# A change to a kernel

A Trainium2 kernel in raw Bass. Each change is traced through the code before it is run; then its result is given, and at the end why.

## The kernel

This version passes the check below. Parts that the changes do not touch are left out, as marked.

~~~python
from contextlib import ExitStack
import concourse.bass as bass
from concourse import mybir
F32 = mybir.dt.float32
F32R = mybir.dt.float32r
ALU = mybir.AluOpType
ACT = mybir.ActivationFunctionType
AX = mybir.AxisListType
def metaformer_kernel(nc, x, x_col, w_d, w_u, w_r, w_l, router_w, router_b, expert_w, expert_b, out):
    HP, P, G, W, BG = out.shape
    B, C, H = G * BG, P // 2, 2 * HP
    E = expert_w.shape[0]
# ... lines 13 to 15 left out
    REG = B * W
    NV, NH = BG * WP, HP * BG
    CH = 4
    NC = REG // CH
    TN = 128
# ... lines 21 to 26 stand in the diff
        def sb(name, shape, dt=F32):
            return ctx.enter_context(nc.sbuf_tensor(name, shape, dt))
        def sem(name):
            return ctx.enter_context(nc.semaphore(name))
        act_buf = sb("act_buf", [P, HP * REG])
        rows = act_buf[:, :].rearrange("p (h g n) -> p h g n", h=H, g=G)
        cols = act_buf[:, :].rearrange("p (j g w b) -> p j g w b", j=HP, g=G, w=W)
        x_in = sb("x_in", [P, 2, CH, NC])
        COLS = 5
# ... lines 36 to 42 stand in the diff
        tok = parts[:, :].rearrange("p (s l n) -> p s l n", s=2, l=2)
        NSM = NG * E
        scratch = sb("scratch", [P, 2 * E * P + 6 * NSM])
        raw_w = scratch[:, 0:2 * nwv].rearrange("p (k s m) -> p k s m", k=2, s=SH)
        new_row = scratch[:, 0:2 * 2 * G * NV].rearrange("p (a q g n) -> p a q g n", a=2, q=2, g=G)
# ... lines 48 to 59 stand in the diff
        kbuf = sb("kbuf", [P, G, HP, BG])
        sq = sb("sq", [P, 2, NC])
        lnv = sb("lnv", [P, 2, NC])
# ... lines 63 to 69 stand in the diff
        rank_w = sb("rank_w", [P, NG, E])
# ... lines 71 to 77 stand in the diff
        CONV = [0, 1]
# ... lines 79 to 88 stand in the diff
        SEQ = 2 * TILES
        QUAD = 4
# ... lines 91 to 96 stand in the diff
        def stage(slot, p):
            return gated[stage_of(TILES * slot + p)]
# ... lines 99 to 104 stand in the diff
        SMN = 17
        GAP_STEP = 8
# ... lines 107 to 113 stand in the diff
        s_wcol = sem("s_wcol")
        s_eraw = sem("s_eraw")
        s_x = [[sem(f"s_x{slot}{g}") for g in range(G)] for slot in range(2)]
        s_id0 = sem("s_id0")
# ... lines 118 to 122 left out
        s_em = sem("s_em")
# ... lines 124 to 137 left out
        s_new = [sem(f"s_new{g}") for g in range(G)]
        s_trv = sem("s_trv")
        s_tra = sem("s_tra")
        s_k = [sem(f"s_k{g}") for g in range(G)]
# ... lines 142 to 156 stand in the diff
        s_g = sem("s_g")
        s_ga = sem("s_ga")
        s_ps = sem("s_ps")
        s_y = sem("s_y")
# ... lines 161 to 163 left out
        def halves(slot):
            return x_in[:, slot].rearrange("p (g a) n -> p g (a n)", g=G)
        @block.sync
        def _(sp):
# ... lines 168 to 175 left out
            for q in range(2):
                half = slice(q * C, (q + 1) * C)
                sp.dma_start(ew[half, 0:E * C].rearrange("p (e c) -> p e c", e=E),
                              expert_w.rearrange("e d c -> d e c")).then_inc(s_eraw, 16)
                sp.dma_start(ew[half, E * C:], router_w).then_inc(s_eraw, 16)
            sp.dma_start(eb[:, 0:E * C],
                          expert_b.rearrange("(o e) c -> o (e c)", o=1).broadcast_to([P, E * C])).then_inc(s_eraw, 16)
            sp.dma_start(eb[:, E * C:], router_b.rearrange("(o e) -> o e", o=1).broadcast_to([P, E])).then_inc(s_eraw, 16)
            with sp.Fori(1, HP // 2) as i:
# ... lines 185 to 187 left out
            def load_columns(k, slot):
                sp.dma_start(x_in[:, slot].rearrange("p c n -> p (c n)")[:, 0:COLS * REG * HP // W], x_col[k]).then_inc(s_xc[slot], 16)
# ... lines 190 to 192 left out
            with sp.Fori(1, NBLK // 2) as i:
# ... lines 194 to 197 left out
            def store(j):
                sp.wait_ge(s_o, 2 + GROUPS * (j + 1))
                for g in range(G):
                    sp.dma_start(out[j, :, g], cols[:, j, g]).then_inc(s_out, 16)
# ... lines 202 to 205 left out
        def _(pool):
            nc.gpsimd.memset(ident[:, :], 0.0).then_inc(s_id0, 1)
            pool.wait_ge(s_id0, 1)
            nc.gpsimd.affine_select(out=ident[:, :], in_=ident[:, :], compare_op=ALU.not_equal, fill=1.0,
                                    base=0, pattern=[[-1, P]], channel_multiplier=1).then_inc(s_id, 1)
            zero = eps_c[:, 2:3]
            def split_x(slot, c, n, b):
                m = n - FRONT
                src = x_in[:, slot, c]
                pool.wait_ge(s_d, n - 1)
                nc.gpsimd.tensor_tensor(x_parts[:, b, 0], src, zero.to_broadcast([P, NC]), ALU.add).then_inc(s_xp, 1)
                pool.wait_ge(s_xp, 2 * m + 1)
                nc.gpsimd.tensor_tensor(x_parts[:, b, 1], src, x_parts[:, b, 0].bitcast(F32), ALU.subtract).then_inc(s_xp, 1)
# ... lines 219 to 222 left out
            with pool.Fori(1, HP // 2) as i:
# ... lines 224 to 227 left out
            def copy_back(u, i, slot, w):
                for g in range(G):
                    pool.wait_ge(s_k[g], u + 1)
                    nc.gpsimd.tensor_tensor(cols[:, :, g, w], kbuf[:, g], x_blk[:, slot, i, g], ALU.add).then_inc(s_cb[g], 1)
# ... lines 232 to 237 left out
            with pool.Fori(1, NBLK // 2 - 1) as k:
# ... lines 239 to 242 left out
            for g in range(G):
                t = cols[:, :, g, 0]
                nc.gpsimd.tensor_tensor(t, t, x_blk[:, 1, COLS - 1, g], ALU.add).then_inc(s_cb[g], 1)
            def pair_sums(j, slot, p):
                pool.wait_ge(s_g, TILES * j + p + 1)
                if p in ACT_TILES:
# ... lines 249 to 260 stand in the diff
            nc.scalar.preload_act_table_set("natural_log_exp_and_others")
            def square(n, b):
                act.wait_ge(s_d, n + 1)
                for dst in (sq_parts[:, b, 0], sq[:, b]):
                    act.activation(dst, banks[CEN[b]][:, 0:NC], ACT.Square).then_inc(s_sqa, 1)
            def inv_std(n, b):
                act.wait_ge(s_v, n + 1)
                act.wait_ge(s_xn, n + 1)
                act.activation(lnv[:, b], banks[VAR[b]][:, 0:NC], ACT.Ln, bias=eps_c[:, 0:1]).then_inc(s_ln, 1)
                act.wait_ge(s_ln, n + 1)
                act.activation(rstd[:, b], lnv[:, b], ACT.Exp, scale=-0.5).then_inc(s_r, 1)
            def first_rows(g):
                act.wait_ge(s_row0, 2 * (g + 1))
                act.activation(carry[:, 0, g], rows[:, 0, g], ACT.Copy).then_inc(s_h[g], 1)
            act.wait_ge(s_cst, NCST)
            act.wait_ge(s_wd, 16)
            act.activation(vw[:, 0, 0], raw_w[:, 0], ACT.Copy).then_inc(s_wh, 1)
            def square_front(k):
                act.wait_ge(s_d, k + 1)
                act.activation(early[:, 0, k % 4], banks[CEN0[k % 4]][:, 0:NC], ACT.Square).then_inc(s_sq, 1)
            def inv_std_front(k):
# ... lines 282 to 284 left out
                act.activation(early[:, 1, k % 4], banks[VAR0[k % 2]][:, 0:NC], ACT.Ln, bias=eps_c[:, 0:1]).then_inc(s_ln, 1)
                act.wait_ge(s_ln, k + 1)
                act.activation(early[:, 2, k % 4], early[:, 1, k % 4], ACT.Exp, scale=-0.5).then_inc(s_r, 1)
# ... lines 288 to 297 left out
            def down_round(t, g):
                act.wait_ge(s_new[g], t)
                act.activation(carry[:, 0, g], rows[:, t, g], ACT.Copy).then_inc(s_h[g], 1)
# ... lines 301 to 310 left out
            act.activation(vw[:, 1, 0], raw_w[:, 1], ACT.Copy).then_inc(s_wh, 1)
            with act.Fori(1, (HP - 2) // 2) as i:
# ... lines 313 to 317 left out
            def round_row(t, par, q):
                for g in range(G):
                    act.wait_ge(s_new[g], t)
                    act.activation(carry[:, 0, g], new_row[:, par, q, g], ACT.Copy).then_inc(s_h[g], 1)
            def move_cross(j, par):
                for g in range(G):
                    for q in range(2):
                        dst = cols[q * C:(q + 1) * C, j, g].rearrange("p (w a) b -> p w a b", a=2)[:, :, 1 - q]
                        src = new_row[(1 - q) * C:(2 - q) * C, par, q, g].rearrange("p (w b) -> p w b", b=BG)
                        act.activation(dst, src, ACT.Copy).then_inc(s_tra, 1)
# ... lines 328 to 330 left out
            with act.Fori(0, (HP - 2) // 2) as i:
# ... lines 332 to 339 left out
            move_cross(0, 0)
            def copy_back(u, w):
                for g in range(G):
                    act.wait_ge(s_k[g], u + 1)
# ... lines 344 to 366 stand in the diff
            def gate_odd(j, slot, p):
                n = TILES * j + p
                act.wait_ge(s_sm, SMN * (j + 1))
                if later(n - stage_age(slot, p) + 1):
                    act.wait_ge(s_y, n - stage_age(slot, p) + 1)
                act.wait_ge(s_p, n + 1)
                for e in range(E):
# ... lines 374 to 418 stand in the diff
            nc.vector.memset(lnv[:, 0, 0:1], 0.0).then_inc(s_o, 2)
            nc.vector.memset(lnv[:, 0, 1:2], 0.0).then_inc(s_tra, 1)
            for g in range(G):
                nc.vector.memset(lnv[:, 1, g:g + 1], 0.0).then_inc(s_cb[g], 1)
            for q in range(2):
                for a in range(2):
                    nc.vector.memset(mean_w[q * C:(q + 1) * C, a * C:(a + 1) * C],
                                     1.0 / C if a == q else 0.0).then_inc(s_cst, 1)
            for e in range(E):
                nc.vector.memset(rank_w[:, :, e], float(E - e)).then_inc(s_cst, 1)
            nc.vector.memset(eps_c[:, 0:1], 1.0e-6).then_inc(s_cst, 1)
            nc.vector.memset(eps_c[:, 1:2], 1.0e-5).then_inc(s_cst, 1)
            nc.vector.memset(eps_c[:, 2:3], 0.0).then_inc(s_cst, 1)
            dve.wait_ge(s_id, 1)
            dve.wait_ge(s_cst, 4)
            nc.vector.tensor_tensor(center_w[:, :], ident[:, :], mean_w[:, :], ALU.subtract).then_inc(s_cst, 1)
            dve.wait_ge(s_cst, NCST)
            nc.vector.tensor_copy(mean_r[:, :], mean_w[:, :]).then_inc(s_cr, 1)
            nc.vector.tensor_copy(center_r[:, :], center_w[:, :]).then_inc(s_cr, 1)
            def low_weights(k):
                dve.wait_ge(s_wh, k + 1)
                nc.vector.tensor_tensor(vw[:, k, 1], raw_w[:, k], vw[:, k, 0].bitcast(F32), ALU.subtract).then_inc(s_wv, 1)
            def normalise_row(n, j, c, q, centred, inv):
                g, a = c // 2, c % 2
                half = slice(q * C, (q + 1) * C)
                dve.wait_ge(s_r, n + 1)
                return nc.vector.tensor_tensor(rows[a * C:(a + 1) * C, 2 * j + q, g], centred[half], inv[half], ALU.mult)
            def normalise_rows(n, b, j, c):
                for q in range(2):
                    last = normalise_row(n, j, c, q, banks[CEN[b]][:, 0:NC], rstd[:, b])
                last.then_inc(s_xn, 1)
            def normalise_front(k, q):
                return normalise_row(k, k // CH, k % CH, q, banks[CEN0[k % 4]][:, 0:NC], early[:, 2, k % 4])
            low_weights(0)
            for g in range(G):
# ... lines 454 to 456 left out
                nc.vector.tensor_tensor(carry[:, 1, g], rows[:, 0, g], carry[:, 0, g].bitcast(F32),
                                        ALU.subtract).then_inc(s_l[g], 1)
# ... lines 459 to 463 left out
            def down_step(t, g, between):
                row = rows[:, t, g]
                dve.wait_ge(s_mm[g], t)
                nc.vector.scalar_tensor_tensor(row, banks[CONV[g]][:, 0:NV], 0.0, row, ALU.max, ALU.add).then_inc(s_new[g], 1)
                between()
                dve.wait_ge(s_h[g], t + 1)
                nc.vector.tensor_tensor(carry[:, 1, g], row, carry[:, 0, g].bitcast(F32), ALU.subtract).then_inc(s_l[g], 1)
            def down_pair(i, norm=(0, 1, 2, 3), finish=(0, 1, 2, 3)):
                for m in range(CH):
                    def between():
                        if m in norm:
                            dve.wait_ge(s_sqa, 2 * (CH * i + m + 1))
                            nc.vector.tensor_tensor(sq_parts[:, m % 2, 1], sq[:, m % 2],
                                                    sq_parts[:, m % 2, 0].bitcast(F32), ALU.subtract).then_inc(s_sqb, 1)
# ... lines 478 to 482 left out
                    elif isinstance(i, int) and i == 0:
# ... lines 484 to 486 left out
            down_pair(1)
            low_weights(1)
            dve.wait_ge(s_cmean, 1)
            dve.wait_ge(s_eraw, 6 * 16)
# ... lines 491 to 509 stand in the diff
            down_pair(HP - 2, (0, 1), (0, 1, 2))
            for g in range(G):
                down_step(H - 1, g, lambda: None)
            def up_step(t, h, par, q):
                for g in range(G):
                    dve.wait_ge(s_mm[g], t)
                    nc.vector.scalar_tensor_tensor(new_row[:, par, q, g], banks[CONV[g]][:, 0:NV], 0.0, rows[:, h, g],
                                                   ALU.max, ALU.add).then_inc(s_new[g], 1)
                    dve.wait_ge(s_h[g], t + 1)
                    nc.vector.tensor_tensor(carry[:, 1, g], new_row[:, par, q, g],
                                            carry[:, 0, g].bitcast(F32), ALU.subtract).then_inc(s_l[g], 1)
            def move_same(j, par):
                for g in range(G):
                    for q in range(2):
                        half = slice(q * C, (q + 1) * C)
                        dst = cols[half, j, g].rearrange("p (w a) b -> p w a b", a=2)[:, :, q]
                        src = new_row[half, par, q, g].rearrange("p (w b) -> p w b", b=BG)
                        nc.vector.tensor_copy(dst, src).then_inc(s_trv, 1)
# ... lines 528 to 533 left out
            with dve.Fori(0, (HP - 2) // 2) as i:
# ... lines 535 to 554 left out
            for g in range(G):
                nc.vector.tensor_copy(kbuf[:, g], cols[:, :, g, 0]).then_inc(s_k[g], 1)
            def col_step(u, w):
                for g in range(G):
                    dve.wait_ge(s_hm[g], u)
                    dve.wait_ge(s_cb[g], u)
                    nc.vector.scalar_tensor_tensor(kbuf[:, g], banks[CONV[g]][:, 0:NH].rearrange("p (j b) -> p j b", j=HP), 0.0,
                                                   cols[:, :, g, w], ALU.max, ALU.add).then_inc(s_k[g], 1)
            with dve.Fori(1, W) as u:
                col_step(u, u)
            with dve.Fori(W, 2 * W - 2) as u:
                w = u * -1 + (2 * W - 2)
# ... lines 567 to 582 stand in the diff
            gap, ex, inv = (best[:, k] for k in range(3))
            work = banks[LOG][:, 0:2 * NSM].rearrange("p (k n e) -> p k n e", k=2, e=E)
            small = banks[LOG][:, 2 * NSM:2 * NSM + 3 * NG].rearrange("p (k n) -> p k n", k=3)
            m1, idx, den = (small[:, k] for k in range(3))
# ... lines 587 to 593 stand in the diff
                    lambda: v.tensor_reduce(idx, hit, AX.X, ALU.max),
                    lambda: v.tensor_tensor(first, rank_w[:, :, :], spread(idx), ALU.is_equal),
                    lambda: v.scalar_tensor_tensor(work[:, 1], first, -BIG, work[:, 0], ALU.mult, ALU.add),
                    lambda: v.tensor_reduce(gap, work[:, 1], AX.X, ALU.max),
                    lambda: v.tensor_tensor(work[:, 1], work[:, 1], spread(gap), ALU.subtract),
                    lambda: v.scalar_tensor_tensor(hit, work[:, 1], 0.0, rank_w[:, :, :], ALU.is_equal, ALU.mult),
                    lambda: v.tensor_reduce(idx, hit, AX.X, ALU.max),
                    lambda: v.tensor_tensor(work[:, 0], rank_w[:, :, :], spread(idx), ALU.is_equal),
                    lambda: v.tensor_scalar(den, ex, 1.0, None, ALU.add),
                    lambda: v.reciprocal(inv, den),
                    lambda: v.tensor_tensor(work[:, 1], work[:, 0], spread(ex), ALU.mult),
                    lambda: v.tensor_tensor(work[:, 0], work[:, 1], first, ALU.add),
                    lambda: v.tensor_tensor(gate[slot], work[:, 0], spread(inv), ALU.mult),
                ]
            def softmax(j, slot, at):
                steps = softmax_steps(j, slot)
# ... lines 610 to 616 stand in the diff
                            dve.wait_ge(s_sm, SMN * j + k)
                        steps[k]().then_inc(s_sm, 1)
            def gate_tile(j, slot, p):
                n = TILES * j + p
                if p == 0:
                    dve.wait_ge(s_sm, SMN * (j + 1))
                if later(n - stage_age(slot, p) + 1):
                    dve.wait_ge(s_y, n - stage_age(slot, p) + 1)
                dve.wait_ge(s_p, n + 1)
                qs = 1 if p in ACT_TILES else 2
                src = twin[(TILES * slot + p) % 2][:, 0:qs].rearrange("p q (e c) -> p q e c", e=E)
                scl = gate[slot][:, 2 * p:2 * p + qs].unsqueeze(3).to_broadcast([P, qs, E, C])
                dst = stage(slot, p)[:, :, 0:qs * C].rearrange("p e (q c) -> p q e c", q=qs)
                nc.vector.tensor_tensor(dst, src, scl, ALU.mult).then_inc(s_g, 1)
            def add_out(j, g):
                lo, hi = g * QUAD, min((g + 1) * QUAD, TILES)
                width, off = (QUAD * TN, 0) if hi < TILES else (TAIL, TN - TAIL)
                dst = flat(j)[:, lo * TN:lo * TN + width]
                dve.wait_ge(s_y, TILES * j + hi)
                nc.vector.tensor_tensor(dst, banks[SUM][:, off:off + width], dst, ALU.add).then_inc(s_o, 1)
            def add_behind(j, p):
                for g in range(GROUPS):
                    end = min((g + 1) * QUAD, TILES) - 1 + LAG
                    if end == p:
# ... lines 641 to 675 stand in the diff
        @block.tensor
        def _(pe):
            mm = nc.tensor.matmul
            def center(n, b):
                pe.wait_ge(s_xn, n + 1)
                pe.wait_ge(s_xp, 2 * (n - FRONT + 1))
                for l in range(2):
                    last = mm(banks[CEN[b]][:, 0:NC], center_r[:, :], x_parts[:, b, l], start=l == 0, stop=l == 1)
                last.then_inc(s_d, 1)
            def variance(n, b):
                pe.wait_ge(s_sqb, n - FRONT + 1)
                for l in range(2):
                    last = mm(banks[VAR[b]][:, 0:NC], mean_r[:, :], sq_parts[:, b, l], start=l == 0, stop=l == 1)
                last.then_inc(s_v, 1)
            def row_step(t, k, g, middle=lambda: None):
                acc = banks[CONV[g]]
                def taps(wpart, cpart, first, final):
                    for si, s in enumerate(SHIFTS):
                        lo, hi = max(0, -s) * BG, min(WP, WP - s) * BG
                        last = mm(acc[:, lo:hi], vw[:, k, wpart, si], carry[:, cpart, g, lo + s * BG:hi + s * BG],
                                  start=first and si == 0, stop=final and si == SH - 1)
                    return last
# ... lines 698 to 751 left out
            mm(banks[PREP[0]][:, 0:E * C], mean_w[:, :], ew[:, 0:E * C], start=True, stop=True)
            mm(banks[PREP[1]][:, 0:E], mean_w[:, :], ew[:, E * C:], start=True, stop=True).then_inc(s_cmean, 1)
            with pe.Fori(2, HP - 2) as i:
# ... lines 755 to 759 left out
            with pe.Fori(H, 2 * H - 2) as t:
                for g in range(G):
                    row_step(t, 1, g)
            def col_step(u, k):
                for g in range(G):
                    pe.wait_ge(s_k[g], u)
                    for si, s in enumerate(SHIFTS):
                        lo, hi = max(0, -s), min(HP, HP - s)
                        last = mm(banks[CONV[g]][:, lo * BG:hi * BG], hw[:, k, si],
                                  kbuf[:, g, lo + s:hi + s].rearrange("p j b -> p (j b)"),
                                  start=si == 0, stop=si == SH - 1)
                    last.then_inc(s_hm[g], 1)
            pe.wait_ge(s_wcol, 2 * 16)
            with pe.Fori(1, W) as u:
# ... lines 774 to 808 stand in the diff
                    if p - 2 in ACT_TILES:
                        pe.wait_ge(s_ga, act_gates(j, p - 2))
                elif later(j) and TILES + p - 2 in ACT_TILES:
                    pe.wait_ge(s_ga, act_gates(j - 1, TILES + p - 2))
                for k, (l, b) in enumerate(TERMS):
                    for q in range(2):
                        half = slice(q * C, (q + 1) * C)
                        last = mm(twin[(TILES * slot + p) % 2][:, q, 0:E * C], tok[half, slot, l, span], em[half, b],
                                  start=k == 0, stop=k == len(TERMS) - 1)
                last.then_inc(s_p, 1)
            def sum_experts(j, slot, p):
                n = TILES * j + p
                pe.wait_ge(s_ps, n + 1)
                if p % QUAD == 0:
                    pe.wait_ge(s_o, GROUPS * j + p // QUAD + 2)
                at = (p % QUAD) * TN
                for e in range(E // 2):
# ... lines 826 to 873 stand in the diff
        'L0_ffn_router_w', 'L0_ffn_router_b', 'L0_ffn_expert_w', 'L0_ffn_expert_b']
GROUPS_OF_BATCH = 2
def lay_rows(np, x):
# ... lines 877 to 879 left out
def lay_columns(np, x, cols=5):
    b, c, h, w = x.shape
    v = x[:, :, :, ::-1].reshape(GROUPS_OF_BATCH, b // GROUPS_OF_BATCH, c, h // 2, 2, w // cols, cols).transpose(5, 4, 2, 6, 0, 3, 1)
    return np.ascontiguousarray(v).reshape(w // cols, 2 * c, -1)
def lay_taps(np, w):
# ... lines 885 to 887 left out
    for k, s in enumerate(shifts):
# ... lines 889 to 898 left out
def kernel(**inputs):
# ... lines 900 to 905 left out
    for name in _INS:
# ... lines 907 to 909 left out
        elif name == 'x_col':
# ... lines 911 to 921 left out
~~~

## The check

Each version is built for the chip and then run in the instruction-level simulator with its race detector on. The run must end, and the outputs must be finite and agree with the reference within bounds. A version can fail by a data race, a semaphore race, a deadlock, NaN or inf, wrong values, a read of memory that it has not written, or a refusal by the build. The simulator fills memory that was never written with NaN and refuses most reads of bytes that still belong to an earlier tile. The race detector takes semaphore waits and drains, with what follows from them, as order. Queue order serves between TensorE's matmuls and transposes, except in the row-tile case below; on another engine it does not order a compute instruction's write after an earlier compute instruction's read, whatever the distance. It also counts as data races, when nothing orders them, two engines on one PSUM bank and 32-partition quadrant, reads included; two matmuls from different row tiles of one tiling mode into one bank and quadrant; and two Pool instructions in which different Q7 cores both read or both write the same 16 partitions, the cores being counted from each operand's start partition. A wait on an engine's compute instruction covers its earlier compute instructions. Most reads of SBUF or PSUM bytes last written under another tensor's name are refused, padding included.

## Change 1, to the kernel above

~~~diff
--- before.py
+++ after.py
@@ -21,6 +21,10 @@
     TILES = -(-REG // TN)
     TAIL = REG - (TILES - 1) * TN
     NG = TILES * 2
+    TC = 3
+    NCK = -(-TILES // TC)
+    TOKS = TILES * TN
+    CLW = P + 2 * E
     BIG = 1.0e30
     ctx = ExitStack()
     with ctx:
@@ -36,7 +40,7 @@
         NBLK = W // COLS
         x_blk = x_in[:, :, :, :].rearrange("p s c n -> p s (c n)")[:, :, 0:COLS * REG * HP // W].rearrange(
             "p s (i g j b) -> p s i g j b", i=COLS, g=G, j=HP)
-        parts = sb("parts", [P, 2 * 2 * REG], F32R)
+        parts = sb("parts", [P, 2 * 2 * TOKS], F32R)
         nwv = SH * P
         vw = parts[:, 0:4 * nwv].rearrange("p (k l s m) -> p k l s m", k=2, l=2, s=SH)
         carry = parts[:, 4 * nwv:4 * nwv + 2 * G * NV].rearrange("p (l g n) -> p l g n", l=2, g=G)
@@ -48,12 +52,16 @@
         sm = scratch[:, 2 * E * P:].rearrange("p (k n e) -> p k n e", k=6, e=E)
         logit, hit, first = (sm[:, k] for k in range(3))
         gate = [sm[:, 3], sm[:, 4]]
-        logit_row = scratch[:, 2 * E * P:2 * E * P + NSM].rearrange("p (t n) -> p t n", n=2 * E)
+        raw_logit = sm[:, 5]
+        xt = x_in[:, :, :, :].rearrange("p s c n -> p (s c n)")
+        tl = xt[:, 0:NCK * TC * CLW].rearrange("p (b t n) -> p b t n", b=NCK, t=TC)
+        sqt = xt[:, NCK * TC * CLW:TC * (NCK * CLW + 2 * P)].rearrange("p (b t n) -> p b t n", b=2, t=TC)
+        stat = sb("stat", [P, 3, 2, 2 * TC])
         late = sb("late", [P, SH * 2 * P])
         hw = late[:, 0:2 * nwv].rearrange("p (k s m) -> p k s m", k=2, s=SH)
         more = sb("more", [P, E * P])
         x_parts = sb("x_parts", [P, 2, 2, NC], F32R)
-        sq_parts = parts[:, 2 * 2 * REG - 2 * 2 * NC:].rearrange("p (b l n) -> p b l n", b=2, l=2)
+        sq_parts = parts[:, 2 * 2 * TOKS - 2 * 2 * NC:].rearrange("p (b l n) -> p b l n", b=2, l=2)
         gated = [scratch[:, 0:E * P], scratch[:, E * P:2 * E * P], late[:, 0:E * P], more[:, :]]
         gated = [g.rearrange("p (e m) -> p e m", e=E) for g in gated]
         early = act_buf[:, (HP - 8) * REG:(HP - 8) * REG + 3 * 4 * NC].rearrange("p (k b n) -> p k b n", k=3, b=4)
@@ -63,7 +71,8 @@
         rstd = sb("rstd", [P, 2, NC])
         ident = sb("ident", [P, P])
         mean_w = sb("mean_w", [P, P])
-        center_w = sb("center_w", [P, P])
+        cl_w = sb("cl_w", [P, CLW])
+        center_w = cl_w[:, 0:P]
         mean_r = sb("mean_r", [P, P], F32R)
         center_r = sb("center_r", [P, P], F32R)
         eps_c = sb("eps_c", [P, 3])
@@ -71,7 +80,6 @@
         ew = sb("ew", [P, E * C + E])
         eb = sb("eb", [P, E * C + E])
         em = sb("em", [P, 2, E * C], F32R)
-        rm = sb("rm", [P, 2, 2, E], F32R)
         best = sb("best", [P, 3, NG])
         twin = [ctx.enter_context(nc.psum_tensor(f"twin{i}", [P, 2, 512], F32)) for i in range(4)]
         banks = [twin[i // 2][:, i % 2] for i in range(8)]
@@ -79,10 +87,10 @@
         CEN, VAR = [2, 3], [4, 5]
         CEN0, VAR0 = [2, 3, 6, 7], [4, 5]
         FRONT = CH + 2
-        TLN = [4, 5]
+        CT, TB = 4, 5
         LOG, SUM = 6, 7
         PREP = [6, 7]
-        FILL_D, FILL_V = [0, 1, 2, 3], [4, 5, 7, 4]
+        FILL_CT, FILL_TB = [4, 0, 1, 2, 3], [5, 7, 5, 7, 5]
         ACT_TILES = (2, 4, 5, 6, 7, 8, 9, 10)
         TERMS = [(0, 0), (0, 1), (1, 0)]
         LAG = 2
@@ -91,6 +99,7 @@
         GROUPS = -(-TILES // QUAD)
         def act_gates(j, p):
             return len(ACT_TILES) * j + sum(a <= p for a in ACT_TILES)
+        bias_row = banks[LOG][:, 2 * NSM + 3 * NG:2 * NSM + 3 * NG + E]
         def stage_of(k):
             k = k % SEQ
             return k % 4 if k < SEQ - 6 else (k - (SEQ - 6)) % 3
@@ -99,6 +108,8 @@
         def stage_age(slot, p):
             k = TILES * slot + p
             return next(d for d in range(1, SEQ) if stage_of(k - d) == stage_of(k))
+        def tiles_of(c):
+            return range(TC * c, min(TC * (c + 1), TILES))
         def later(n):
             return not isinstance(n, int) or n > 0
         NCST = 4 + E + 3 + 1
@@ -107,7 +118,6 @@
         EX_STEP = 12
         STEP_AT = [(7, 0), (7, 1), (7, 2), (8, 0), (8, 1), (8, 2), (9, 0), (9, 1), (9, 2), (10, 0), (10, 1), (10, 2),
                    (11, 0), (11, 1), (11, 2), (12, 0), (12, 1)]
-        LOGITS_AT = (4, 5, 5, 6)
         EXP_TILE = STEP_AT[GAP_STEP - 1][0] + 1
         s_wd = sem("s_wd")
         s_wu = sem("s_wu")
@@ -142,15 +152,16 @@
         s_hm = [sem(f"s_hm{g}") for g in range(G)]
         s_xc = [sem("s_xc0"), sem("s_xc1")]
         s_cb = [sem(f"s_cb{g}") for g in range(G)]
-        s_d2 = sem("s_d2")
+        s_ct = sem("s_ct")
         s_sq2 = sem("s_sq2")
-        s_v2 = sem("s_v2")
+        s_cp = sem("s_cp")
+        s_vr = sem("s_vr")
         s_ln2 = sem("s_ln2")
         s_r2 = sem("s_r2")
         s_xn2 = sem("s_xn2")
+        s_tb = sem("s_tb")
         s_th = sem("s_th")
         s_tl = sem("s_tl")
-        s_lt = sem("s_lt")
         s_sm = sem("s_sm")
         s_ex = sem("s_ex")
         s_p = sem("s_p")
@@ -249,12 +260,32 @@
                     pool.wait_ge(s_ga, act_gates(j, p))
                 buf = stage(slot, p)
                 nc.gpsimd.tensor_tensor(buf[:, 0:4], buf[:, 0:4], buf[:, 4:8], ALU.add).then_inc(s_ps, 1)
-            def region(j, slot):
+            def scale_tokens(j, slot, c):
+                n, b, k = NCK * j + c, (slot + c) % 2, len(tiles_of(c))
+                inv = stat[:, 2, b, 0:2 * k].rearrange("p (t q) -> p t q", q=2).unsqueeze(3)
+                lg = raw_logit[:, 2 * TC * c:2 * TC * c + 2 * k].rearrange("p (t q) e -> p t q e", q=2)
+                xl = tl[:, c, 0:k, P:].rearrange("p t (q e) -> p t q e", q=2)
+                xn = tl[:, c, 0:k, 0:P].rearrange("p t (q c) -> p t q c", q=2)
+                pool.wait_ge(s_cp, n + 1)
+                pool.wait_ge(s_r2, n + 1)
+                if c == 0 and later(j):
+                    pool.wait_ge(s_sm, SMN * (j - 1) + 1)
+                nc.gpsimd.tensor_tensor(lg, xl, inv.to_broadcast([P, k, 2, E]), ALU.mult)
+                nc.gpsimd.tensor_tensor(xn, xn, inv.to_broadcast([P, k, 2, C]), ALU.mult).then_inc(s_xn2, 1)
+            def region(j, slot, now):
                 for p in range(TILES):
+                    if now is not None and 2 <= p < NCK + 2:
+                        scale_tokens(now, 1 - slot, p - 2)
                     pair_sums(j, slot, p)
-            with pool.Fori(0, HP // 2) as i:
-                region(2 * i, 0)
-                region(2 * i + 1, 1)
+            for c in range(NCK):
+                scale_tokens(0, 0, c)
+            region(0, 0, 1)
+            with pool.Fori(1, HP // 2 - 1) as i:
+                region(2 * i - 1, 1, 2 * i)
+                region(2 * i, 0, 2 * i + 1)
+            region(HP - 3, 1, HP - 2)
+            region(HP - 2, 0, HP - 1)
+            region(HP - 1, 1, None)
         @block.scalar
         def _(act):
             act.dma_start(raw_w[:, 0], w_d).then_inc(s_wd, 16)
@@ -344,23 +375,31 @@
                     act.activation(cols[:, :, g, w], kbuf[:, g], ACT.Copy).then_inc(s_cb[g], 1)
             with act.Fori(1, W - 1) as u:
                 copy_back(u, u)
-            def norm_square(j, c, bank=None):
-                act.wait_ge(s_d2, CH * j + c + 1)
-                src = banks[TLN[c % 2] if bank is None else bank]
-                act.activation(sq[:, c % 2], src[:, 0:NC], ACT.Square).then_inc(s_sq2, 1)
-            def norm_std(j, c, bank=None):
-                n = CH * j + c
-                src = banks[TLN[1 - c % 2] if bank is None else bank]
-                act.wait_ge(s_v2, n + 1)
-                act.activation(lnv[:, c % 2], src[:, 0:NC], ACT.Ln, bias=eps_c[:, 1:2]).then_inc(s_ln2, 1)
+            def copy_tokens(j, slot, c, bank=CT):
+                n, b, k = NCK * j + c, (slot + c) % 2, len(tiles_of(c))
+                src = banks[bank][:, 0:TC * CLW].rearrange("p (t n) -> p t n", t=TC)[:, 0:k]
+                act.wait_ge(s_ct, n + 1)
+                if later(n - 1):
+                    act.wait_ge(s_vr, n - 1)
+                if later(j):
+                    act.wait_ge(s_tb, n - NCK + 1)
+                act.activation(sqt[:, b, 0:k], src[:, :, 0:P], ACT.Square).then_inc(s_sq2, 1)
+                act.activation(tl[:, c, 0:k], src, ACT.Copy).then_inc(s_cp, 1)
+            def inv_std_tokens(j, slot, c):
+                n, b, k = NCK * j + c, (slot + c) % 2, len(tiles_of(c))
+                act.wait_ge(s_vr, n + 1)
+                if later(n - 1):
+                    act.wait_ge(s_xn2, n - 1)
+                act.activation(stat[:, 1, b, 0:2 * k], stat[:, 0, b, 0:2 * k], ACT.Ln, bias=eps_c[:, 1:2], scale=1.0 / C).then_inc(s_ln2, 1)
                 act.wait_ge(s_ln2, n + 1)
-                act.activation(rstd[:, c % 2], lnv[:, c % 2], ACT.Exp, scale=-0.5).then_inc(s_r2, 1)
-            def first_part(j, slot, c, bank=None):
-                xn = banks[TLN[c % 2] if bank is None else bank]
-                act.wait_ge(s_xn2, CH * j + c + 1)
+                act.activation(stat[:, 2, b, 0:2 * k], stat[:, 1, b, 0:2 * k], ACT.Exp, scale=-0.5).then_inc(s_r2, 1)
+            def first_part(j, slot, c, bank=TB):
+                n, k = NCK * j + c, len(tiles_of(c))
+                act.wait_ge(s_tb, n + 1)
                 if c == 0 and later(j - 1):
                     act.wait_ge(s_p, TILES * (j - 1))
-                act.activation(tok[:, slot, 0, c * NC:(c + 1) * NC], xn[:, 0:NC], ACT.Identity, bias=1.0).then_inc(s_th, 1)
+                act.activation(tok[:, slot, 0, TC * TN * c:TC * TN * c + TN * k], banks[bank][:, 0:TN * k],
+                               ACT.Identity, bias=1.0).then_inc(s_th, 1)
             def exponential(j):
                 act.wait_ge(s_sm, SMN * j + GAP_STEP)
                 act.activation(best[:, 1], best[:, 0], ACT.Exp).then_inc(s_ex, 1)
@@ -374,45 +413,35 @@
                     last = act.activation(stage(slot, p)[:, e, C:P], twin[(TILES * slot + p) % 2][:, 1, e * C:(e + 1) * C],
                                           ACT.Copy, scale=gate[slot][:, 2 * p + 1, e:e + 1])
                 last.then_inc(s_ga, 1)
-            def region(j, slot, now, ahead):
+            def region(j, slot, now):
                 for p in range(TILES):
-                    if now is not None and p == EXP_TILE:
-                        exponential(now)
-                    if now is not None and j is not None:
-                        if p in (0, 2, 4):
-                            first_part(now, 1 - slot, p // 2 + 1)
-                        if p in (0, 2):
-                            norm_square(now, p // 2 + 2)
-                        if p in (1, 3):
-                            norm_std(now, (p + 3) // 2)
-                    if ahead is not None:
-                        if p == 9:
-                            norm_square(ahead, 0)
-                        if p == 10:
-                            norm_std(ahead, 0)
-                        if p == 11:
-                            first_part(ahead, slot, 0)
-                            norm_square(ahead, 1)
-                        if p == 12:
-                            norm_std(ahead, 1)
-                    if j is not None and p in ACT_TILES:
+                    if now is not None:
+                        if p == EXP_TILE:
+                            exponential(now)
+                        if 2 <= p < NCK + 2:
+                            inv_std_tokens(now, 1 - slot, p - 2)
+                    if p in ACT_TILES:
                         gate_odd(j, slot, p)
-            norm_square(0, 0, FILL_D[0])
-            for c in range(CH):
-                if c < CH - 1:
-                    norm_square(0, c + 1, FILL_D[c + 1])
+                    if now is not None:
+                        if p < NCK:
+                            copy_tokens(now, 1 - slot, p)
+                        if 3 <= p < NCK + 3:
+                            first_part(now, 1 - slot, p - 3)
+            for c in range(NCK + 2):
+                if c < NCK:
+                    copy_tokens(0, 0, c, FILL_CT[c])
+                if 1 <= c <= NCK:
+                    inv_std_tokens(0, 0, c - 1)
                 if c >= 2:
-                    act.wait_ge(s_xn2, c - 1)
-                norm_std(0, c, FILL_V[c])
-                first_part(0, 0, c, FILL_D[c])
-            region(None, 1, 0, 1)
-            region(0, 0, 1, 2)
+                    first_part(0, 0, c - 2, FILL_TB[c - 2])
+            exponential(0)
+            region(0, 0, 1)
             with act.Fori(1, HP // 2 - 1) as i:
-                region(2 * i - 1, 1, 2 * i, 2 * i + 1)
-                region(2 * i, 0, 2 * i + 1, 2 * i + 2)
-            region(HP - 3, 1, HP - 2, HP - 1)
-            region(HP - 2, 0, HP - 1, None)
-            region(HP - 1, 1, None, None)
+                region(2 * i - 1, 1, 2 * i)
+                region(2 * i, 0, 2 * i + 1)
+            region(HP - 3, 1, HP - 2)
+            region(HP - 2, 0, HP - 1)
+            region(HP - 1, 1, None)
         @block.vector
         def _(dve):
             nc.vector.memset(best[:, :, :], 0.0).then_inc(s_xn, 2)
@@ -491,19 +520,16 @@
             nc.vector.tensor_tensor(ew[:, 0:E * C], ew[:, 0:E * C], banks[PREP[0]][:, 0:E * C], ALU.subtract).then_inc(s_em, 1)
             nc.vector.tensor_tensor(ew[:, E * C:], ew[:, E * C:], banks[PREP[1]][:, 0:E], ALU.subtract).then_inc(s_em, 1)
             dve.wait_ge(s_em, 2)
-            nc.vector.scalar_tensor_tensor(ew[:, :], eb[:, :], 1.0 / C, ew[:, :], ALU.mult, ALU.add).then_inc(s_em, 1)
-            dve.wait_ge(s_em, 3)
+            nc.vector.scalar_tensor_tensor(ew[:, 0:E * C], eb[:, 0:E * C], 1.0 / C, ew[:, 0:E * C], ALU.mult, ALU.add).then_inc(s_em, 1)
+            nc.vector.memset(cl_w[:, P:], 0.0).then_inc(s_em, 1)
+            dve.wait_ge(s_em, 4)
             nc.vector.tensor_copy(em[:, 0], ew[:, 0:E * C]).then_inc(s_em, 1)
-            nc.vector.memset(rm[:, :, :, :].bitcast(F32), 0.0).then_inc(s_em, 1)
-            dve.wait_ge(s_em, 5)
             for q in range(2):
                 half = slice(q * C, (q + 1) * C)
-                nc.vector.tensor_copy(rm[half, 0, q], ew[half, E * C:]).then_inc(s_em, 1)
+                nc.vector.tensor_copy(cl_w[half, P + q * E:P + (q + 1) * E], ew[half, E * C:]).then_inc(s_em, 1)
+            nc.vector.tensor_copy(bias_row, eb[:, E * C:]).then_inc(s_em, 1)
+            dve.wait_ge(s_em, 8)
             nc.vector.tensor_tensor(em[:, 1], ew[:, 0:E * C], em[:, 0].bitcast(F32), ALU.subtract).then_inc(s_em, 1)
-            dve.wait_ge(s_em, 7)
-            for q in range(2):
-                half = slice(q * C, (q + 1) * C)
-                nc.vector.tensor_tensor(rm[half, 1, q], ew[half, E * C:], rm[half, 0, q].bitcast(F32), ALU.subtract).then_inc(s_em, 1)
             with dve.Fori(1, (HP - 2) // 2) as i:
                 for u in range(2):
                     down_pair(2 * i + u)
@@ -567,16 +593,18 @@
                 col_step(u, w)
             def flat(j):
                 return cols[:, j].rearrange("p g w b -> p (g w b)")
-            def normalise(j, c, bank=None):
-                n = CH * j + c
-                xn = banks[TLN[c % 2] if bank is None else bank][:, 0:NC]
-                dve.wait_ge(s_r2, n + 1)
-                nc.vector.tensor_tensor(xn, xn, rstd[:, c % 2], ALU.mult).then_inc(s_xn2, 1)
-            def second_part(j, slot, c, bank=None):
-                xn = banks[TLN[c % 2] if bank is None else bank]
-                dve.wait_ge(s_th, CH * j + c + 1)
-                span = slice(c * NC, (c + 1) * NC)
-                nc.vector.scalar_tensor_tensor(tok[:, slot, 1, span], xn[:, 0:NC], 1.0, tok[:, slot, 0, span].bitcast(F32),
+            def square_sums(j, slot, c):
+                n, b, k = NCK * j + c, (slot + c) % 2, len(tiles_of(c))
+                dve.wait_ge(s_sq2, n + 1)
+                if later(n - 1):
+                    dve.wait_ge(s_ln2, n - 1)
+                nc.vector.tensor_reduce(stat[:, 0, b, 0:2 * k], sqt[:, b, 0:k].rearrange("p t (q c) -> p (t q) c", q=2),
+                                        AX.X, ALU.add).then_inc(s_vr, 1)
+            def second_part(j, slot, c, bank=TB):
+                n, k = NCK * j + c, len(tiles_of(c))
+                dve.wait_ge(s_th, n + 1)
+                span = slice(TC * TN * c, TC * TN * c + TN * k)
+                nc.vector.scalar_tensor_tensor(tok[:, slot, 1, span], banks[bank][:, 0:TN * k], 1.0, tok[:, slot, 0, span].bitcast(F32),
                                                ALU.add, ALU.subtract).then_inc(s_tl, 1)
             def spread(v):
                 return v.unsqueeze(2).to_broadcast([P, NG, E])
@@ -587,7 +615,7 @@
             def softmax_steps(j, slot):
                 v = nc.vector
                 return [
-                    lambda: v.tensor_reduce(logit_row, banks[LOG][:, 0:2 * NSM].rearrange("p (t l n) -> p t n l", l=2, n=2 * E), AX.X, ALU.add),
+                    lambda: v.tensor_tensor(logit, raw_logit, bias_row.unsqueeze(1).to_broadcast([P, NG, E]), ALU.add),
                     lambda: v.tensor_reduce(m1, logit, AX.X, ALU.max),
                     lambda: v.tensor_tensor(work[:, 0], logit, spread(m1), ALU.subtract),
                     lambda: v.scalar_tensor_tensor(hit, work[:, 0], 0.0, rank_w[:, :, :], ALU.is_equal, ALU.mult),
@@ -610,7 +638,7 @@
                 for k in range(SMN):
                     if STEP_AT[k] == at:
                         if k == 0:
-                            dve.wait_ge(s_lt, j + 1)
+                            dve.wait_ge(s_xn2, NCK * (j + 1))
                         elif k == EX_STEP:
                             dve.wait_ge(s_ex, j + 1)
                         if k > 0:
@@ -641,35 +669,35 @@
                         add_out(j, g)
                     elif end == TILES + p and later(j):
                         add_out(j - 1, g)
-            def region(j, slot, now, ahead):
+            def region(j, slot, now):
                 for p in range(TILES):
-                    if now is not None and j is not None and p in (0, 2, 4):
-                        normalise(now, p // 2 + 1)
-                    if ahead is not None and p == 11:
-                        normalise(ahead, 0)
                     for part in range(3):
-                        if j is not None:
-                            if part == 2:
-                                add_behind(j, p)
-                            elif part == 0:
-                                gate_tile(j, slot, p)
+                        if part == 0:
+                            gate_tile(j, slot, p)
+                            if now is not None:
+                                if 1 <= p < NCK + 1:
+                                    square_sums(now, 1 - slot, p - 1)
+                                if 4 <= p < NCK + 4:
+                                    second_part(now, 1 - slot, p - 4)
+                        if part == 2:
+                            add_behind(j, p)
                         if now is not None:
                             softmax(now, 1 - slot, (p, part))
-                    if now is not None and j is not None and p in (0, 2, 4):
-                        second_part(now, 1 - slot, p // 2 + 1)
-                    if ahead is not None and p == 11:
-                        second_part(ahead, slot, 0)
-            for c in range(CH):
-                normalise(0, c, FILL_D[c])
-                second_part(0, 0, c, FILL_D[c])
-            region(None, 1, 0, 1)
-            region(0, 0, 1, 2)
+            for c in range(NCK + 2):
+                if c < NCK:
+                    square_sums(0, 0, c)
+                if c >= 2:
+                    second_part(0, 0, c - 2, FILL_TB[c - 2])
+            for p in range(TILES):
+                for part in range(3):
+                    softmax(0, 0, (p, part))
+            region(0, 0, 1)
             with dve.Fori(1, HP // 2 - 1) as i:
-                region(2 * i - 1, 1, 2 * i, 2 * i + 1)
-                region(2 * i, 0, 2 * i + 1, 2 * i + 2)
-            region(HP - 3, 1, HP - 2, HP - 1)
-            region(HP - 2, 0, HP - 1, None)
-            region(HP - 1, 1, None, None)
+                region(2 * i - 1, 1, 2 * i)
+                region(2 * i, 0, 2 * i + 1)
+            region(HP - 3, 1, HP - 2)
+            region(HP - 2, 0, HP - 1)
+            region(HP - 1, 1, None)
             for g in range(GROUPS):
                 if min((g + 1) * QUAD, TILES) - 1 + LAG >= TILES:
                     add_out(HP - 1, g)
@@ -774,35 +802,34 @@
                 col_step(u, 0)
             with pe.Fori(W, 2 * W - 2) as u:
                 col_step(u, 1)
-            def center_tokens(j, c, bank=None):
-                n = CH * j + c
-                if bank is None:
-                    pe.wait_ge(s_ln2, n)
-                dst = banks[TLN[c % 2] if bank is None else bank]
-                mm(dst[:, 0:NC], center_w[:, :], cols[:, j].rearrange("p g w b -> p (g w b)")[:, c * NC:(c + 1) * NC],
-                   start=True, stop=True).then_inc(s_d2, 1)
-            def variance_tokens(j, c, bank=None):
-                n = CH * j + c
-                pe.wait_ge(s_sq2, n + 1)
-                if bank is None:
-                    pe.wait_ge(s_tl, n)
-                dst = banks[TLN[1 - c % 2] if bank is None else bank]
-                mm(dst[:, 0:NC], mean_w[:, :], sq[:, c % 2], start=True, stop=True).then_inc(s_v2, 1)
             def tile_lo(p):
                 return min(p * TN, REG - TN)
-            def logits(j, slot, c):
-                pe.wait_ge(s_tl, CH * j + c + 1)
-                if c == 0 and later(j):
-                    pe.wait_ge(s_sm, SMN * j)
-                for p in range(TILES):
-                    if c * NC < tile_lo(p) + TN <= (c + 1) * NC:
-                        for l in range(2):
-                            last = mm(banks[LOG][:, 4 * E * p:4 * E * (p + 1)], tok[:, slot, l, tile_lo(p):tile_lo(p) + TN],
-                                      rm[:, :, :, :].rearrange("p l q e -> p (l q e)"), start=l == 0, stop=l == 1)
-                if c == CH - 1:
-                    last.then_inc(s_lt, 1)
+            def tokens(j, slot, c, bank=CT):
+                n = NCK * j + c
+                if later(n):
+                    if bank == CT:
+                        pe.wait_ge(s_cp, n)
+                flat = cols[:, j].rearrange("p g w b -> p (g w b)")
+                for i, p in enumerate(tiles_of(c)):
+                    last = mm(banks[bank][:, CLW * i:CLW * (i + 1)], flat[:, tile_lo(p):tile_lo(p) + TN], cl_w[:, :],
+                              start=True, stop=True)
+                last.then_inc(s_ct, 1)
+            def channels(j, slot, c, bank=TB):
+                n = NCK * j + c
+                pe.wait_ge(s_xn2, n + 1)
+                if bank == TB:
+                    if later(n):
+                        pe.wait_ge(s_tl, n)
+                elif c >= 2:
+                    pe.wait_ge(s_tl, n - 1)
+                for i, p in enumerate(tiles_of(c)):
+                    last = mm(banks[bank][:, TN * i:TN * (i + 1)], tl[:, c, i, 0:P], ident[:, :],
+                              start=True, stop=True, is_transpose=True)
+                last.then_inc(s_tb, 1)
             def experts(j, slot, p):
-                n, span = TILES * j + p, slice(tile_lo(p), tile_lo(p) + TN)
+                n, span = TILES * j + p, slice(TN * p, TN * (p + 1))
+                if p % TC == 0:
+                    pe.wait_ge(s_tl, NCK * j + p // TC + 1)
                 if later(n - 1):
                     pe.wait_ge(s_g, n - 1)
                 if p >= 2:
@@ -826,48 +853,32 @@
                     last = mm(banks[SUM][:, at:at + TN], stage(slot, p)[:, e], ident[:, :],
                               start=e == 0, stop=e == E // 2 - 1, is_transpose=True)
                 last.then_inc(s_y, 1)
-            def region(j, slot, now, ahead):
+            def region(j, slot, now):
                 for p in range(TILES):
-                    if j is not None:
-                        experts(j, slot, p)
+                    experts(j, slot, p)
                     if now is not None:
-                        if j is not None and p in (1, 3):
-                            variance_tokens(now, (p + 3) // 2)
-                        if j is not None and p in (0, 2):
-                            center_tokens(now, p // 2 + 2)
-                        for c in range(CH):
-                            if p == LOGITS_AT[c]:
-                                logits(now, 1 - slot, c)
-                    if ahead is not None:
-                        if p == 9:
-                            center_tokens(ahead, 0)
-                        if p in (10, 12):
-                            variance_tokens(ahead, p // 2 - 5)
-                        if p == 11:
-                            center_tokens(ahead, 1)
-                    if j is not None:
-                        if p >= LAG:
-                            sum_experts(j, slot, p - LAG)
-                        elif later(j):
-                            sum_experts(j - 1, 1 - slot, TILES + p - LAG)
-            pe.wait_ge(s_em, 10)
+                        if p < NCK:
+                            tokens(now, 1 - slot, p)
+                        if 3 <= p < NCK + 3:
+                            channels(now, 1 - slot, p - 3)
+                    if p >= LAG:
+                        sum_experts(j, slot, p - LAG)
+                    elif later(j):
+                        sum_experts(j - 1, 1 - slot, TILES + p - LAG)
+            pe.wait_ge(s_em, 9)
             for g in range(G):
                 pe.wait_ge(s_cb[g], 2 * W - 1)
-            center_tokens(0, 0, FILL_D[0])
-            for c in range(CH):
-                if c < CH - 1:
-                    center_tokens(0, c + 1, FILL_D[c + 1])
-                if c == CH - 1:
-                    pe.wait_ge(s_ln2, 1)
-                variance_tokens(0, c, FILL_V[c])
-            region(None, 1, 0, 1)
-            region(0, 0, 1, 2)
-            with pe.Fori(1, HP // 2 - 1) as i:
-                region(2 * i - 1, 1, 2 * i, 2 * i + 1)
-                region(2 * i, 0, 2 * i + 1, 2 * i + 2)
-            region(HP - 3, 1, HP - 2, HP - 1)
-            region(HP - 2, 0, HP - 1, None)
-            region(HP - 1, 1, None, None)
+            for c in range(NCK):
+                tokens(0, 0, c, FILL_CT[c])
+            for c in range(NCK):
+                channels(0, 0, c, FILL_TB[c])
+            region(0, 0, 1)
+            for i in range(1, HP // 2 - 1):
+                region(2 * i - 1, 1, 2 * i)
+                region(2 * i, 0, 2 * i + 1)
+            region(HP - 3, 1, HP - 2)
+            region(HP - 2, 0, HP - 1)
+            region(HP - 1, 1, None)
             for p in range(TILES - LAG, TILES):
                 sum_experts(HP - 1, 1, p)
 _INS = ['x', 'x_col', 'L0_conv_w_d', 'L0_conv_w_u', 'L0_conv_w_r', 'L0_conv_w_l',
~~~

### Trace

1. Hunks in order.
- Constants `TC=3`, `NCK`, `TOKS`, `CLW=P+2*E`.
- `parts` grows to `4*TOKS`, and `sq_parts` moves with its end.
- `raw_logit = sm[:,5]`. `tl` and `sqt` are views of `x_in`. `stat` is new.
- `cl_w` holds `center_w`; `rm` goes.
- Banks: `CT=4`, `TB=5`, `FILL_CT`, `FILL_TB`, and `bias_row` in bank 6.
- `tiles_of` is added; `LOGITS_AT`, `s_d2`, `s_v2` and `s_lt` go; `s_ct`, `s_cp`, `s_vr` and `s_tb` come.
- Pool gains `scale_tokens`. ACT gains `copy_tokens`, `inv_std_tokens` and a new `first_part`.
- DVE gets a new weight set-up, `square_sums`, a new `second_part` and a new softmax step 0.
- PE gains `tokens` and `channels`, a new span in `experts`, and a Python loop in place of its `Fori`.

2. Sizes. `STEP_AT` ends at tile 12 and `FILL_CT` has 5 entries, so TILES=13 and NCK=5; `buf[:, 4:8]` gives E=8. Then NG=26, NSM=208, CLW=144. A CT bank holds 3*144=432 of 512 words. Bank 6 holds 416+78+8=502 words, so `bias_row` is 494..501 and fits. `tl` takes 2160 words and `sqt` 768, 2928 in all. `x_in` has 8*NC; REG above 1536 and divisible by 4 gives NC≥385, so at least 3080. Both views fit.

3. Space. `parts` grows by 4*(1664-REG) words, under 2 KiB; `cl_w` adds 64 B, `stat` 144 B, and `rm` returns 128 B. The total cannot be formed because HP is not printed; the growth is small.

4. Tail tile. `tokens` reads `tile_lo(12)=REG-128`, and the result is stored at 1536..1663 of `tok`, which `experts` reads as `TN*p`. `add_out` still takes `off = TN - TAIL`. The last chunk has k=1, so `first_part` writes exactly 1536..1663. The indices agree.

5. Weight set-up counts: subtractions give `s_em` 1 and 2, the stt 3, the memset of `cl_w[:,P:]` 4, `em[:,0]` 5, two router copies 7, `bias_row` 8, `em[:,1]` 9. `dve.wait_ge(s_em, 4)` orders the copies after the memset, and `wait_ge(s_em, 8)` precedes the read of `em[:,0]`. PE waits for 9. No wait exceeds what is produced.

6. Arithmetic. `center_w` is symmetric, so flat.T @ `cl_w` gives centred tokens plus x times the centred router weights; multiplying by the inverse deviation and adding `bias_row` is the router. The router part of `ew` no longer receives eb/C, so the bias is not counted twice. The variance is the square sum with `scale=1.0/C` and eps column 1. Index 2*p+q of `raw_logit` matches `gate[slot][:, 2*p...]`.

7. Could bank 6 be overwritten after `bias_row` is written? The PREP matmul into it is read before (`s_cmean`, then `s_em`), later centring uses `CEN` 2 and 3, experts use `twin` 0 and 1, fills use 0..5 and 7, and the old `logits` writer is gone. Softmax `work` and `small` end at 494. Only DVE touches it. Step 0 has one PSUM input, which the Trainium skill's PSUM page allows.

8. First writes of `tl` and `sqt` over `x_in`. PE waits `s_cb[g] >= 2*W-1`. The column phase makes 1 (memset) + (W-2) by ACT + (W-1)+1 by Pool, with Pool's middle lines left out; this sum equals the wait, so Pool's last reads of `x_blk` are included. ACT writes only after `s_ct`. The bytes stay under the name `x_in`.

9. Fill on PE. `tokens` use banks 4,0,1,2,3. `channels` use 5,7,5,7,5: c=2 waits `s_tl>=2`, c=3 waits `s_tl>=n-1=2`, which covers c=1 in bank 7, and c=4 waits 4. Does `experts(0,0,0)` hit banks that ACT still reads? `channels` c=4 waited `s_xn2>=5`, and Pool waited `s_cp>=5`, so all five copies are complete. SUM is bank 7, last read by `second_part` c=3; the wait `s_tl>=4` closes it.

10. Fill on ACT and DVE. ACT trip 2: copy 2 needs `s_vr>=1`, inv_std 1 needs `s_vr>=2`, first_part 0 needs `s_tb>=1`. DVE trip 2 does square_sums 2 (`s_sq2>=3`, `s_ln2>=1`), then second_part 0. ACT trip 3 needs `s_vr>=3`, which DVE trip 2 gives before its wait on `s_th`. Trips 5 and 6 finish first_part 3 and 4. `exponential(0)` needs `s_sm>=8`, produced by the DVE softmax loop through step 7 (`gap`); step 12 then gets `s_ex`. No cycle.

11. Steady region, chunk c. `tokens` at PE step c; copy at ACT c; squares at DVE c+1; inv_std at ACT c+2; scale at Pool c+2; `channels` at PE c+3; first_part at ACT c+3; second_part at DVE c+4. `channels(c)` waits for `second_part(c-1)`, at DVE step c+3, behind `gate_tile(c+3)`, whose `experts` precede `channels` in PE's step, and behind square_sums(c+2), whose tokens were PE step c+2. No loop of waits. Softmax step 0 at (7,0) needs Pool step 6; the exponential at ACT step 9 needs DVE (8,1).

12. Reuse of buffers. n=5j+c has the parity of slot+c, so `b` alternates across chunks and rows. `sqt`: ACT waits `s_vr>=n-1`. `stat[:,0]`: DVE waits `s_ln2>=n-1`. `stat[:,1]` and `stat[:,2]`: `s_xn2>=n-1` says Pool n-2 ended, and Pool had waited for Exp n-2, which also orders Ln's overwrite after Exp's read on ACT itself. `tl[:,c]`: `s_tb>=n-NCK+1` covers PE and, through `s_xn2`, Pool. Bank 4: `s_cp>=n` covers both ACT reads. Bank 5: `s_tl>=n`.

13. `raw_logit`. Pool's first multiply has no increment, but the second on the same engine carries `s_xn2`, so the DVE wait covers both. The overwrite for the next row waits `s_sm >= SMN*(j-1)+1`, the step that read it. Each Q7 core keeps its own partitions.

14. `tok` overwrites `vw`, `carry` and `sq_parts`: ACT comes after `s_tb`, which covers PE's earlier reads. For j=2, `s_p>=13` protects slot 0. `add_out` into `cols[:,j]` waits `s_y`, later than PE's `tokens(j)` reads.

15. Loops. Regions run 0; pairs (2i-1, 2i) for i=1..HP/2-2; then HP-3, HP-2, HP-1, identically on all four engines. PE's Python loop gives integer waits of the same values. The four-dimensional Pool operands have three free dims, like `gate_tile`'s.

16. Weighing. No access lacks an order. The riskiest is PE writing banks 0..3 and 7 just after the fill, closed by `pe.wait_ge(s_xn2, n + 1)` and `s_tl>=4` in `channels`. What is left open is the unprinted space total and builder details. The forecast is a pass.

Verdict before the run: it passes the check (chance of passing: 83 in 100).

### Result

The version passed the check. It also gave the right result on a Trainium2 chip.

## Why change 1 passed

A near version deadlocked:

~~~text
DeadlockException: Deadlock detected!
simulate(): machine quiescent with 22 timeline(s) still parked — deadlock:
  Core 0: ACT waits for PE, PE waits for ACT.
  The program has branches, so an instruction said to be still to come may never run.
  Core 0: ACT is stuck at I-1647 (Activation, kernel.py:385): s_tb (Sem151) is 5 and must be >= 6. PE I-4891 (Matmult, kernel.py:825) would add 1, but comes 6 instructions after I-4884, where PE is stuck; 84 more instructions would add to it.
  Core 0: PE is stuck at I-4884 (Matmult, kernel.py:813): s_cp (Sem146) is 7 and must be >= 8. A
~~~

From that version to this one (the hunks that bear on the fault; one other is left out):

~~~diff
--- before.py
+++ after.py
@@ -55,6 +55,6 @@
         raw_logit = sm[:, 5]
         xt = x_in[:, :, :, :].rearrange("p s c n -> p (s c n)")
-        tl = xt[:, 0:2 * TC * CLW].rearrange("p (b t n) -> p b t n", b=2, t=TC)
-        sqt = xt[:, 2 * TC * CLW:2 * TC * (CLW + P)].rearrange("p (b t n) -> p b t n", b=2, t=TC)
+        tl = xt[:, 0:NCK * TC * CLW].rearrange("p (b t n) -> p b t n", b=NCK, t=TC)
+        sqt = xt[:, NCK * TC * CLW:TC * (NCK * CLW + 2 * P)].rearrange("p (b t n) -> p b t n", b=2, t=TC)
         stat = sb("stat", [P, 3, 2, 2 * TC])
         late = sb("late", [P, SH * 2 * P])
@@ -265,6 +265,6 @@
                 inv = stat[:, 2, b, 0:2 * k].rearrange("p (t q) -> p t q", q=2).unsqueeze(3)
                 lg = raw_logit[:, 2 * TC * c:2 * TC * c + 2 * k].rearrange("p (t q) e -> p t q e", q=2)
-                xl = tl[:, b, 0:k, P:].rearrange("p t (q e) -> p t q e", q=2)
-                xn = tl[:, b, 0:k, 0:P].rearrange("p t (q c) -> p t q c", q=2)
+                xl = tl[:, c, 0:k, P:].rearrange("p t (q e) -> p t q e", q=2)
+                xn = tl[:, c, 0:k, 0:P].rearrange("p t (q c) -> p t q c", q=2)
                 pool.wait_ge(s_cp, n + 1)
                 pool.wait_ge(s_r2, n + 1)
@@ -382,7 +382,8 @@
                 if later(n - 1):
                     act.wait_ge(s_vr, n - 1)
-                    act.wait_ge(s_tb, n - 1)
+                if later(j):
+                    act.wait_ge(s_tb, n - NCK + 1)
                 act.activation(sqt[:, b, 0:k], src[:, :, 0:P], ACT.Square).then_inc(s_sq2, 1)
-                act.activation(tl[:, b, 0:k], src, ACT.Copy).then_inc(s_cp, 1)
+                act.activation(tl[:, c, 0:k], src, ACT.Copy).then_inc(s_cp, 1)
             def inv_std_tokens(j, slot, c):
                 n, b, k = NCK * j + c, (slot + c) % 2, len(tiles_of(c))
@@ -823,5 +824,5 @@
                     pe.wait_ge(s_tl, n - 1)
                 for i, p in enumerate(tiles_of(c)):
-                    last = mm(banks[bank][:, TN * i:TN * (i + 1)], tl[:, b, i, 0:P], ident[:, :],
+                    last = mm(banks[bank][:, TN * i:TN * (i + 1)], tl[:, c, i, 0:P], ident[:, :],
                               start=True, stop=True, is_transpose=True)
                 last.then_inc(s_tb, 1)
~~~

The riskiest point is ACT's wait before it overwrites `tl`. In a region, ACT runs `copy_tokens` for chunk c at step c. PE runs `channels` for that chunk only at step c+3, after that step's `tokens` for chunk c+3.

The near version had two `tl` buffers and `act.wait_ge(s_tb, n - 1)`. Chunk n=7 (row 1, c=2) then needed `s_tb` 6, which is `channels` n=5. PE runs that at step 3, behind `tokens` n=8, whose `pe.wait_ge(s_cp, n)` needs the copy of n=7. The message shows both ends: `s_tb` 5 of 6 on ACT, `s_cp` 7 of 8 on PE.

Now `tl` has NCK=5 buffers and the wait is `act.wait_ge(s_tb, n - NCK + 1)` under `if later(j)`. For n=7 it asks for 3, while the first row has already given 5. For c=4 (n=9) it asks for 5, again only the previous row's chunks. So a copy never waits for a `channels` that PE issues later in the same region. The wait still covers PE's read of the reused buffer.

The deciding rule is the one the message shows for PE: an engine stopped at a wait issues nothing behind it.

The trace in hindsight. The forecast was right. Step 12 holds the deciding line, quoting `s_tb>=n-NCK+1`, but uses it only for buffer reuse. Step 11 tests the `channels` and `second_part` chain and says "No loop of waits" of it. That is true, yet the pair that broke the near version, the copy's `s_tb` wait against the `s_cp` wait in `tokens`, is not run there. One detail of step 11 is false: `STEP_AT[GAP_STEP - 1]` is `(9, 1)`, so `EXP_TILE` is 10, and the exponential runs at ACT step 10 and needs DVE (9,1), not step 9 and (8,1). The order it argues still holds, since the needed DVE step comes one tile before. Step 8 took Pool's count "(W-1)+1" partly from left-out lines, and step 7 on bank 6 also depends on left-out matmuls. The result settles the space left open in steps 3 and 16, and the deadlock question.

To carry over. When a producer engine's buffer wait points at a consumer several pipeline steps later on another in-order queue, check that the consumer does not sit behind an instruction that itself waits for the producer's step held by that wait or for a later one; here five buffers make the wait name only a consumer issued ahead of any such instruction.
